# A change to a kernel

A Trainium2 kernel in Tile for eight cores. Each change is traced through the code before it is run; then its result is given, and at the end why.

## The inputs

From the reference program:

~~~python
kernel_name = 'mk_decoder_preln_d1_seqx_r8_41138e'
~~~

The reference program's inputs, by name, type and shape, before any split over the cores:

~~~text
x: bfloat16 [32, 64, 512]
ctx_1024: bfloat16 [32, 64, 128]
mask_SxS2_ff0: bfloat16 [64, 64]
L0_attn_in_proj_w: bfloat16 [18560, 512]
L0_attn_conv_w: bfloat16 [10240, 1, 4]
L0_attn_conv_b: bfloat16 [10240]
L0_attn_dt_bias: bfloat16 [128]
L0_attn_A_log: bfloat16 [128]
L0_attn_D: bfloat16 [128]
L0_attn_norm_w: bfloat16 [8192]
L0_attn_out_w: bfloat16 [512, 8192]
L0_ffn_A: bfloat16 [4, 16, 512]
L0_ffn_B: bfloat16 [4, 512, 16]
L0_ffn_Wr: bfloat16 [4, 512]
~~~

## The kernel

This version passes the check below.

~~~python
import concourse.bass as bass
from concourse import mybir
from concourse.masks import make_identity
AF = mybir.ActivationFunctionType
ALU = mybir.AluOpType
AX = mybir.AxisListType
BF = mybir.dt.bfloat16
F32 = mybir.dt.float32
CORES = ("core_a", "core_b", "hbm")
GROUPS = [list(range(8))]
EPS = 1e-5
def input_shard_spec():
    return {
        "x": (CORES, None, None),
        "ctx_1024": (CORES, None, None),
        "L0_attn_dt_bias": (CORES,),
        "L0_attn_A_log": (CORES,),
        "L0_attn_D": (CORES,),
        "L0_attn_norm_w": (CORES,),
        "L0_attn_out_w": (None, CORES),
    }
def kernel(tc, ins, outs):
    nc = tc.nc
    out = outs[0]
    x_in = ins["x"]
    w_in = ins["L0_attn_in_proj_w"]
    cw_in = ins["L0_attn_conv_w"]
    cb_in = ins["L0_attn_conv_b"]
    V, S, G, T = nc.vector, nc.scalar, nc.gpsimd, nc.tensor
    from contextlib import ExitStack
    with ExitStack() as es:
        cst = es.enter_context(tc.sbuf_pool(name="cst", bufs=1))
        wk = es.enter_context(tc.sbuf_pool(name="wk", bufs=2))
        prt = es.enter_context(tc.sbuf_pool(name="prt", bufs=1))
        raw_es = ExitStack()
        raw = raw_es.enter_context(tc.sbuf_pool(name="raw", bufs=1))
        pp = es.enter_context(tc.psum_pool(name="pp", bufs=2))
        def psA(shape, dt=F32, name="psA"):
            return pp.tile(shape, dt, tag="A", bufs=2, name=name)
        def psS(shape, dt=F32, name="psS"):
            return pp.tile(shape, dt, tag="S", bufs=2, name=name)
        x_raw = cst.tile([128, 2, 512], BF, name="x_raw")
        for q in range(2):
            (nc.sync if q == 0 else nc.scalar).dma_start(out=x_raw[:, q, :], in_=x_in[2 * q:2 * q + 2, :, :].rearrange("s t c -> (s t) c"))
        pid = nc.sync.partition_id()
        w_raw = raw.tile([128, 18, 512], BF, name="w_raw")
        part0 = prt.tile([128, 8, 512], BF, name="part0")
        wdt_raw = part0[0:16, 0, :]
        cw = cst.tile([128, 10, 4], BF, name="cw")
        cbBC = cst.tile([128, 2], BF, name="cbBC")
        ow_raw = w_raw[:, 8:16, :].rearrange("p (k a) h -> p k (a h)", a=2)
        nc.sync.dma_start(out=w_raw[:, 16, :], in_=w_in[bass.ds(pid * 128 + 16384, 128), :])
        nc.sync.dma_start(out=w_raw[:, 17, :], in_=w_in[bass.ds(pid * 128 + 17408, 128), :])
        wx = w_in[bass.ds(pid * 1024 + 8192, 1024), :].rearrange("(c p) h -> p c h", p=128)
        wz = w_in[bass.ds(pid * 1024, 1024), :].rearrange("(c p) h -> p c h", p=128)
        nc.sync.dma_start(out=w_raw[:, 8:12, :], in_=wx[:, 0:4, :])
        nc.sync.dma_start(out=wdt_raw, in_=w_in[bass.ds(pid * 16 + 18432, 16), :])
        nc.sync.dma_start(out=cw[:, 8, :], in_=cw_in[bass.ds(pid * 128 + 8192, 128), :, :].rearrange("p o k -> p (o k)"))
        nc.sync.dma_start(out=cw[:, 9, :], in_=cw_in[bass.ds(pid * 128 + 9216, 128), :, :].rearrange("p o k -> p (o k)"))
        nc.sync.dma_start(out=cbBC[:, 0:1], in_=cb_in[bass.ds(pid * 128 + 8192, 128)].unsqueeze(1))
        nc.sync.dma_start(out=cbBC[:, 1:2], in_=cb_in[bass.ds(pid * 128 + 9216, 128)].unsqueeze(1))
        cbx = cst.tile([128, 8, 64], BF, name="cbx")
        V.memset(cbx[:], 0.0)
        dtb = cst.tile([128, 16], BF, name="dtb")
        alog = cst.tile([128, 16], BF, name="alog")
        dsk = cst.tile([128, 8], BF, name="dsk")
        for t_, nm in ((alog, "L0_attn_A_log"), (dtb, "L0_attn_dt_bias")):
            S.dma_start(out=t_[:], in_=ins[nm][:].unsqueeze(0).broadcast_to([128, 16]))
        for hh in range(2):
            S.dma_start(out=dsk[64 * hh:64 * hh + 64, :], in_=ins["L0_attn_D"][8 * hh:8 * hh + 8].unsqueeze(0).broadcast_to([64, 8]))
        nw = cst.tile([128, 8], BF, name="nw")
        cbT = cst.tile([128, 8], BF, name="cbT")
        ctxr = cst.tile([128, 4, 128], BF, name="ctxr")
        msk = cst.tile([128, 64], BF, name="msk")
        fa = cst.tile([68, 512], BF, name="fa")
        fb = cst.tile([128, 4, 4, 16], BF, name="fb")
        ident = cst.tile([128, 128], BF, name="ident")
        make_identity(nc, ident[:])
        mhalf = cst.tile([128, 1], F32, name="mhalf")
        pmh = cst.tile([128, 2], F32, name="pmh")
        G.memset(pmh[:, 0:1], -0.5)
        G.memset(pmh[:, 1:2], 0.5)
        G.memset(mhalf[:], -0.5)
        trig = cst.tile([128, 128], BF, name="trig")
        G.memset(trig[:], 1.0)
        G.affine_select(out=trig[:], in_=trig[:], pattern=[[-1, 128]], compare_op=ALU.is_gt, fill=0.0, base=0, channel_multiplier=1)
        G.memset(trig[64:128, 0:64], 0.0)
        tri = cst.tile([128, 64], BF, name="tri")
        G.memset(tri[:], 1.0)
        for r in range(2):
            G.affine_select(out=tri[64 * r:64 * r + 64, :], in_=tri[64 * r:64 * r + 64, :], pattern=[[1, 64]],
                            compare_op=ALU.is_ge, fill=0.0, base=0, channel_multiplier=-1)
        onez = cst.tile([128, 64], BF, name="onez")
        G.memset(onez[:], 0.0)
        for r in range(2):
            G.memset(onez[64 * r:64 * r + 1, :], 1.0)
        XP, BP = [], []
        for b in range(2):
            t_ = cst.tile([128, 8, 8, 67], BF, name=f"xp{b}")
            G.memset(t_[:, :, :, 0:3], 0.0)
            XP.append(t_)
            t2 = cst.tile([128, 2, 8, 67], BF, name=f"bp{b}")
            G.memset(t2[:, :, :, 0:3], 0.0)
            BP.append(t2)
        es.enter_context(tc.manual_schedule(engines={mybir.EngineType.PE, mybir.EngineType.Activation, mybir.EngineType.DVE, mybir.EngineType.SP}))
        Aneg = cst.tile([128, 16], F32, name="Aneg")
        dum = cst.tile([128, 1], F32, name="dum")
        def ln_stats(src, n=128, st=None):
            mv = wk.tile([n, 2], F32, tag="ln_mv", name="ln_mv")
            rs = wk.tile([n, 1], F32, tag="ln_rs", name="ln_rs")
            if st is None:
                st = wk.tile([n, 6], F32, tag="ln_st", name="ln_st")
                V.bn_stats(st[:], src)
            V.bn_aggr(mv[:], st[:])
            V.tensor_scalar(rs[:], mv[:, 1:2], EPS, None, op0=ALU.add)
            G.tensor_tensor(rs[:], rs[:], mhalf[0:n, :], op=ALU.pow)
            return mv, rs
        def ln_apply(src, dst, mv, rs):
            V.tensor_scalar(dst, src, mv[:, 0:1], rs[:, 0:1], op0=ALU.subtract, op1=ALU.mult)
        xn = [part0[:, 1, :], w_raw[:, 16, :]]
        snd = [part0[:, 2, :].rearrange("p (a k t) -> p a k t", a=2, t=64), w_raw[:, 17, :].rearrange("p (a k t) -> p a k t", a=2, t=64)]
        xT = [cst.tile([128, 8, 4, 64], BF, name=f"xT{q}") for q in range(4)]
        S.activation(dum[:], mhalf[:], AF.Exp)
        S.activation(Aneg[:], alog[:], AF.Exp)
        S.activation(dum[:], mhalf[:], AF.Softplus)
        WT = cst.tile([128, 4, 18, 128], BF, name="WT")
        WdT = cst.tile([128, 4, 16], BF, name="WdT")
        npr = [0]
        def warm0(n, w, mov):
            wt = psA([64, 512], F32, name="wt")
            for _ in range(n):
                T.matmul(wt[:], w, mov, start=True, stop=True)
        warm0(8, cbx[:, 0, :], cbx[:].rearrange("p c d -> p (c d)"))
        def wprep(c):
            tp = pp.tile([128, 4, 128], BF, tag=("S", "E")[npr[0] // 2 % 2], bufs=2, name="tp")
            for k in range(4):
                T.transpose(tp[:, k, :], w_raw[:, c, 128 * k:128 * k + 128], ident[:])
            if npr[0] % 2:
                S.copy(WT[:, :, c, :], tp[:])
            else:
                V.tensor_copy(WT[:, :, c, :], tp[:])
            npr[0] += 1
        def ln_own(pc):
            ln_apply(x_raw[:, pc, :], xn[pc], *ln_stats(x_raw[:, pc, :]))
        def send_own(pc):
            tp = psA([128, 4, 128], BF, name="tp")
            for k in range(4):
                T.transpose(tp[:, k, :], xn[pc][:, 128 * k:128 * k + 128], ident[:])
            for hf in range(2):
                V.tensor_copy(snd[pc][:, hf], tp[:, :, 64 * hf:64 * hf + 64])
            if pc == 0:
                V.memset(w_raw[0:1, 12:16, 0:1], 0.0)
            with tc.collective(replica_groups=GROUPS, shared_outs=[xT[2 * pc][:], xT[2 * pc + 1][:]], sems=2) as cc:
                inc = [cc.remote_dma_broadcast_einops(
                    xT[2 * pc + hf][:].rearrange("p r k t -> p r (k t)"), snd[pc][:, hf].rearrange("p k t -> p (k t)"),
                    remote_sem=cc.sems[hf], repeat="R p c -> S p R c") for hf in range(2)]
                for hf in range(2):
                    cc.wait_inc(cc.sems[hf], inc[hf], acquire=[xT[2 * pc + hf][:]])
        ln_own(0)
        send_own(0)
        st_own1 = ln_stats(x_raw[:, 1, :])
        nc.sync.dma_start(out=w_raw[:, 12:16, :], in_=wx[:, 4:8, :])
        nc.sync.dma_start(out=cw[:, 0:8, :], in_=cw_in[bass.ds(pid * 1024, 1024), :, :].rearrange("(c p) o k -> p c (o k)", p=128))
        for r in range(2):
            nc.sync.dma_start(out=cbx[64 * r:64 * r + 1, :, :],
                              in_=cb_in[bass.ds(pid * 1024, 1024)].rearrange("(c r d) -> r c d", r=2, d=64)[r:r + 1])
        nc.sync.dma_start(out=cbT[:], in_=cb_in[bass.ds(pid * 1024, 1024)].rearrange("(c p) -> p c", p=128))
        nc.sync.dma_start(out=w_raw[:, 0:8, :], in_=wz)
        nc.sync.dma_start(out=nw[:], in_=ins["L0_attn_norm_w"][:].rearrange("(c p) -> p c", p=128))
        I2 = cst.tile([128, 64], BF, name="I2")
        V.tensor_tensor(I2[:], ident[:, 0:64], ident[:, 64:128], op=ALU.add)
        I4 = cst.tile([128, 32], BF, name="I4")
        V.tensor_tensor(I4[:], I2[:, 0:32], I2[:, 32:64], op=ALU.add)
        V.tensor_scalar(Aneg[:], Aneg[:], -1.0, None, op0=ALU.mult)
        wprep(16)
        wprep(17)
        warm0(4, ident[:, 0:64], w_raw[:, 16, :])
        wprep(8)
        wprep(9)
        wprep(10)
        tp = psA([128, 4, 16], BF, name="tpd")
        for k in range(4):
            T.transpose(tp[:, k, :], part0[0:16, 0, 128 * k:128 * k + 128], ident[0:16, 0:16])
        V.tensor_copy(WdT[:], tp[:])
        dts = [cst.tile([128, 8, 2, 8], F32, name=f"dt2{pc}") for pc in range(2)]
        dAs = [cst.tile([128, 8, 16], BF, name=f"dA{pc}") for pc in range(2)]
        def dtcalc(pc):
            pd = psS([128, 8, 16], F32, name="pd")
            for t in range(8):
                if t == 4:
                    yield
                for k in range(4):
                    for a in range(2):
                        T.matmul(pd[64 * a:64 * a + 64, t, :], xT[2 * pc + t // 4][:, 2 * (t % 4) + a, k, :], WdT[:, k, :],
                                 start=(k == 0), stop=(k == 3), skip_group_check=True)
            v = wk.tile([128, 8, 16], F32, name="dtv", bufs=1)
            V.tensor_tensor(v[:], pd[:], dtb[:].unsqueeze(1).broadcast_to([128, 8, 16]), op=ALU.add)
            dt = wk.tile([128, 8, 16], F32, name="dt", bufs=1)
            S.activation(dt[:], v[:], AF.Softplus)
            if pc == 0:
                S.activation(dum[:], mhalf[:], AF.Exp)
            if pc == 0:
                for r in range(2):
                    V.memset(ctxr[64 * r:64 * r + 1, :, 0:1], 0.0)
            if pc == 1:
                yield
            V.tensor_tensor(dAs[pc][:], dt[:], Aneg[:].unsqueeze(1).broadcast_to([128, 8, 16]), op=ALU.mult)
            for hh, s in ((0, 0), (0, 1), (1, 0), (1, 1)):
                if True:
                    nc.sync.dma_start(out=dts[pc][64 * hh:64 * hh + 64, :, s, :], in_=dt[64 * s:64 * s + 64, :, 8 * hh:8 * hh + 8])
        cwf = cst.tile([128, 2, 4], F32, name="cwf")
        V.tensor_copy(cwf[:], cw[:, 8:10, :])
        cbf = cst.tile([128, 2], F32, name="cbf")
        DI = cst.tile([128, 8, 64], BF, name="DI")
        G.tensor_tensor(DI[:], I2[:].unsqueeze(1).broadcast_to([128, 8, 64]),
                        dsk[:].unsqueeze(2).broadcast_to([128, 8, 64]), op=ALU.mult)
        dgx = cst.tile([128, 4, 8, 64], BF, name="dgx")
        for k in range(4):
            G.tensor_tensor(dgx[:, k], I2[:].unsqueeze(1).broadcast_to([128, 8, 64]),
                            cw[:, 0:8, k].unsqueeze(2).broadcast_to([128, 8, 64]), op=ALU.mult)
        triE = cst.tile([128, 64, 8], BF, name="triE")
        V.tensor_copy(triE[:], tri[:].unsqueeze(2).broadcast_to([128, 64, 8]))
        OWT = cst.tile([128, 8, 4, 128], BF, name="OWT")
        nwf = cst.tile([128, 8], F32, name="nwf")
        cwx = cst.tile([128, 8, 4], F32, name="cwx")
        cbTf = cst.tile([128, 8], F32, name="cbTf")
        NOFF = (2, 4, 3, 3)
        UP = [cst.tile([128, (6, 8)[b], 8, 64], BF, name=f"up{b}") for b in range(2)]
        def owprep():
            for c in range(8):
                tp = psS([128, 4, 128], BF, name="tp")
                for k in range(4):
                    T.transpose(tp[:, k, :], ow_raw[:, k, 128 * c:128 * c + 128], ident[:])
                S.activation(OWT[:, c], tp[:], AF.Copy, scale=nwf[:, c:c + 1])
                yield
        bd = cst.tile([128, 4], BF, name="bd")
        msk4d = cst.tile([128, 64], BF, name="msk4d")
        kT = w_raw[:, 4:6, :].rearrange("p a (b t) -> p (a b) t", t=64)
        Kb = cst.tile([128, 16, 4, 64], BF, name="Kb")
        Vb = cst.tile([128, 32, 2, 17], BF, name="Vb")
        fAT = cst.tile([128, 4, 68], BF, name="fAT")
        fBT = cst.tile([64, 4, 128], BF, name="fBT")
        crep = w_raw[0:64, 0:4, :].rearrange("p a (b c d) -> p (a b) c d", c=4, d=16)
        nident = cst.tile([128, 128], BF, name="nident")
        ones = raw.tile([128, 128], BF, name="ones")
        nsA = cst.tile([128, 68], F32, name="nsA")
        def attn_consts():
            V.tensor_scalar(nident[:], ident[:], -1.0, None, op0=ALU.mult)
            V.memset(ones[:], 1.0)
            for r in range(2):
                G.memset(bd[64 * r:64 * r + 64, :], 1.0)
                G.affine_select(out=bd[64 * r:64 * r + 64, :], in_=bd[64 * r:64 * r + 64, :], pattern=[[-16, 4]], compare_op=ALU.is_ge, fill=0.0, base=0, channel_multiplier=1)
                G.affine_select(out=bd[64 * r:64 * r + 64, :], in_=bd[64 * r:64 * r + 64, :], pattern=[[16, 4]], compare_op=ALU.is_ge, fill=0.0, base=15, channel_multiplier=-1)
            V.memset(Vb[:], 0.0)
            for r in range(2):
                G.tensor_copy(Vb[64 * r:64 * r + 64, :, r, 0:16], ctxr[64 * r:64 * r + 64].rearrange("p s (g d) -> p (s g) d", d=16))
                G.memset(Vb[64 * r:64 * r + 64, :, r, 16:17], 1.0)
            V.tensor_scalar(msk4d[:], msk[:], 4.0, None, op0=ALU.mult)
            yield
            crepf = w_raw[0:64, 0:4, :].rearrange("p a h -> p (a h)")
            for s in range(4):
                tp = psS([128, 4, 64], F32, name="tpk")
                for ct in range(4):
                    o_ = (s * 4 + ct) * 128
                    T.matmul(tp[:, ct, :], crepf[:, o_:o_ + 128], ident[0:64, 0:64], start=True, stop=True)
                V.tensor_copy(kT[:, 4 * s:4 * s + 4, :], tp[:])
                G.tensor_tensor(Kb[:, 4 * s:4 * s + 4], kT[:, 4 * s:4 * s + 4, :].unsqueeze(2).broadcast_to([128, 4, 4, 64]),
                                bd[:].unsqueeze(1).unsqueeze(3).broadcast_to([128, 4, 4, 64]), op=ALU.mult)
                yield
            tp = psS([128, 4, 68], BF, name="tpf")
            for k in range(4):
                T.transpose(tp[:, k, :], fa[:, 128 * k:128 * k + 128], ident[0:68, 0:68])
            V.tensor_copy(fAT[:], tp[:])
            yield
            tp = psS([64, 4, 128], BF, name="tpf2")
            for k in range(4):
                T.transpose(tp[:, k, :], fb[:, k].rearrange("p e r -> p (e r)"), ident[:])
            V.tensor_scalar(fBT[:], tp[:], 2.0, None, op0=ALU.mult)
            tp = psS([128, 68], F32, name="tps")
            for k in range(4):
                T.matmul(tp[:], ones[:], fAT[:, k, :], start=(k == 0), stop=(k == 3))
            V.tensor_scalar(nsA[:], tp[:], -1.0, None, op0=ALU.mult)
            yield
        part = [part0, None]
        ev = [None, None]
        partA, recv = [None], [None]
        class Q:
            pass
        def mkq(qi):
            q = Q()
            q.pc, q.hf = qi // 2, qi % 2
            q.rhs = lambda k: xT[qi][:, :, k, :]
            q.xp, q.bp, q.up = XP[qi % 2], BP[qi % 2], UP[qi % 2]
            q.noff = NOFF[qi]
            q.t0 = (0, 0, 0, 0) if qi else (1, 2)
            q.qi = qi
            q.dt = dts[q.pc][:, 4 * q.hf:4 * q.hf + 4]
            q.dA = dAs[q.pc][:, 4 * q.hf:4 * q.hf + 4]
            q.bc = wk.tile([128, 2, 512], BF, name="bc")
            q.sz = wk.tile([128, 8, 512], BF, name="sz", bufs=1)
            q.xs = wk.tile([128, 4, 1024], BF, name="xs", bufs=1)
            q.L = [None] * 4
            q.cv = [None] * 4
            q.rh = [None] * 4
            q.odd = lambda t: t % 2 == 1
            q.py = [None] * 4
            q.ycv = ((1, 3), (1, 3), (1,), ())[qi]
            q.xac = [None] * 8
            q.g = [None] * 4
            return q
        def inproj(q, c):
            ps = psA([128, 512], F32, name="pin")
            for k in range(4):
                T.matmul(ps[:], WT[:, k, c, :], q.rhs(k), start=(k == 0), stop=(k == 3))
            return ps
        def do_bc(q, b):
            ps = inproj(q, 16 + b)
            S.copy(q.bp[:, b, :, 3:67], ps[:].rearrange("p (s t) -> p s t", t=64))
        def bcconv(q):
            q.ac = [wk.tile([128, 8, 64], F32, name="bcac", bufs=2) for _ in range(2)]
            for b in range(2):
                ac = q.ac[b]
                V.tensor_scalar(ac[:], q.bp[:, b, :, 0:64], cwf[:, b, 0:1], None, op0=ALU.mult)
                yield
                for k in range(1, 4):
                    V.scalar_tensor_tensor(ac[:], q.bp[:, b, :, k:k + 64], cwf[:, b, k:k + 1], ac[:], op0=ALU.mult, op1=ALU.add)
                    yield
        def do_bcsilu(q):
            for b in range(2):
                S.activation(q.bc[:, b, :], q.ac[b][:].rearrange("p s t -> p (s t)"), AF.Silu, bias=cbf[:, b:b + 1])
        def do_x(q, c, v=False, dx=False):
            dx = dx or q.qi == 0
            ps = inproj(q, 8 + c)
            (V.tensor_copy if v else S.copy)(q.xp[:, c, :, 3:67], ps[:].rearrange("p (s t) -> p s t", t=64))
            if c % 4 < q.noff:
                if not dx:
                    ac = q.xac[c] = wk.tile([128, 8, 64], F32, name="xac", bufs=3)
                    S.activation(ac[:], ps[:].rearrange("p (s t) -> p s t", t=64), AF.Identity, bias=cbTf[:, c:c + 1], scale=cwx[:, c, 3:4])
        def xconv(q, c):
            xadd(q, c)
            b = 2 * q.t0[c % 4]
            for k in range(3):
                dst = q.up[:, 2 * (c % 4) + c // 4, b:] if k == 2 else q.xac[c][:, b:]
                V.scalar_tensor_tensor(dst, q.xp[:, c, b:, k:k + 64], cwx[:, c, k:k + 1], q.xac[c][:, b:], op0=ALU.mult, op1=ALU.add)
                yield
        def xadd(q, c):
            if q.xac[c] is None:
                ac = q.xac[c] = wk.tile([128, 8, 64], F32, name="xac", bufs=3)
                V.tensor_scalar(ac[:, 2 * q.t0[c % 4]:], q.xp[:, c, 2 * q.t0[c % 4]:, 3:67], cwx[:, c, 3:4], cbTf[:, c:c + 1], op0=ALU.mult, op1=ALU.add)
        def do_z(q, c):
            ps = inproj(q, c)
            S.activation(q.sz[:, c, :], ps[:], AF.Silu)
        def do_rh(q, t):
            rh = wk.tile([128, 2, 64, 8], BF, name="rh", bufs=4)
            (G if q.qi % 2 else V).tensor_tensor(rh[:], triE[:].unsqueeze(1).broadcast_to([128, 2, 64, 8]), q.dA[:, t].rearrange("p (a h) -> p a h", a=2).unsqueeze(2).broadcast_to([128, 2, 64, 8]), op=ALU.mult)
            q.rh[t] = rh
        def do_e(q, t):
            rh = q.rh[t]
            cv = t == 0 or (q.qi == 0 and t == 3)
            e1 = q.qi == 0 and t == 1
            L = wk.tile([128, 2, 8, 64], BF, name="L", bufs=6)
            pe = [pp.tile([128, 64, 8], F32, tag=(f"cv{s}" if cv else "E" if t == 2 or e1 else "S"), bufs=(1 if cv else 2), name="pe") for s in range(2)]
            for hh in range(2):
                for s in range(2):
                    sl = slice(64 * s, 64 * s + 64)
                    T.matmul(pe[s][64 * hh:64 * hh + 64], trig[sl, sl], rh[sl, hh], start=True, stop=True, skip_group_check=True)
            for s in range(2):
                S.activation(L[:, s], pe[s][:].rearrange("p i h -> p h i"), AF.Exp)
            q.L[t] = L
        def do_ldt(q, t):
            L = q.L[t]
            G.tensor_tensor(L[:], L[:], q.dt[:, t].unsqueeze(3).broadcast_to([128, 2, 8, 64]), op=ALU.mult)
        def do_cb(q, t):
            pcb = psS([128, 2, 64], F32, name="pcb")
            for s in range(2):
                o_ = t * 128 + s * 64
                for hh in range(2):
                    T.matmul(pcb[64 * hh:64 * hh + 64, s, :], q.bc[:, 0, o_:o_ + 64], q.bc[:, 1, o_:o_ + 64], start=True, stop=True, skip_group_check=True)
            cbm = wk.tile([128, 2, 64], BF, name="cbm")
            V.tensor_tensor(cbm[:], pcb[:], tri[:].unsqueeze(1).broadcast_to([128, 2, 64]), op=ALU.mult)
            L = q.L[t]
            V.tensor_tensor(L[:], L[:], cbm[:].unsqueeze(2).broadcast_to([128, 2, 8, 64]), op=ALU.mult)
            (V if q.qi == 3 and t == 3 else G).tensor_tensor(L[:], L[:], DI[:].unsqueeze(1).broadcast_to([128, 2, 8, 64]), op=ALU.add)
        def do_conv(q, t, s):
            noff = sum(t >= v for v in q.t0[:q.noff])
            if s == 0:
                q.cv[t] = [pp.tile([128, 512], F32, tag=(f"cv{r}" if q.odd(t) else "E"), bufs=(1 if q.odd(t) else 2), name=f"cv{r}") for r in range(2)]
                for c, s_ in [(c, s_) for s_ in range(2) for c in range(noff)]:
                    for r in range(2):
                        for hh in range(2):
                            o_ = 256 * s_ + 64 * c
                            T.matmul(q.cv[t][r][64 * hh:64 * hh + 64, o_:o_ + 64], q.up[64 * r:64 * r + 64, 2 * c + hh, 2 * t + s_, :],
                                     I2[64 * r:64 * r + 64, :], start=True, stop=True, skip_group_check=True)
                for hh in range(2 if noff < 4 else 0):
                    for r in range(2):
                        T.matmul(q.cv[t][r][64 * hh:64 * hh + 64, :].rearrange("p (s c d) -> p s c d", s=2, d=64)[:, :, noff:], onez[64 * r:64 * r + 64, :],
                                 cbx[64 * r:64 * r + 64, 4 * hh + noff:4 * hh + 4, :].unsqueeze(1).broadcast_to([64, 2, 4 - noff, 64]),
                                 start=True, stop=False, skip_group_check=True)
            pc_ = q.cv[t]
            for c in range(noff, 4):
                for k in range(4):
                    for r in range(2):
                        for hh in range(2):
                            o_ = 256 * s + 64 * c
                            T.matmul(pc_[r][64 * hh:64 * hh + 64, o_:o_ + 64],
                                     q.xp[64 * r:64 * r + 64, 4 * hh + c, 2 * t + s, k:k + 64],
                                     dgx[64 * r:64 * r + 64, k, 4 * hh + c, :], start=False, stop=(k == 3), skip_group_check=True)
            if s == 1:
                for r in range(2):
                    S.activation(q.xs[:, t].rearrange("p (c r d) -> p r c d", r=2, d=64)[:, r],
                                 pc_[r][:].rearrange("p (c d) -> p c d", d=64), AF.Silu)
        def do_y(q, t, gate=True):
            cvt = t in q.ycv
            py = q.py[t] = [pp.tile([128, 4, 128], F32, tag=(f"cv{hh}" if cvt else "S" if q.qi == 3 and t == 1 else "E"), bufs=(1 if cvt else 2), name="py") for hh in range(2)]
            L = q.L[t]
            for s in range(2):
                for c in range(4):
                    for hh in range(2):
                        for r in range(2):
                            sl = slice(64 * hh, 64 * hh + 64)
                            o_ = ((s * 4 + c) * 2 + r) * 64
                            T.matmul(py[hh][64 * r:64 * r + 64, c, 64 * s:64 * s + 64], q.xs[sl, t, o_:o_ + 64], L[sl, s, 2 * c + r, :],
                                     start=True, stop=True, skip_group_check=True)
            if gate:
                do_g(q, t)
        def do_g(q, t):
            py = q.py[t]
            g = wk.tile([128, 8, 128], BF, name="g")
            o_ = t * 128
            for hh in range(2):
                V.tensor_tensor(g[:, 4 * hh:4 * hh + 4, :], py[hh][:], q.sz[:, 4 * hh:4 * hh + 4, o_:o_ + 128], op=ALU.mult)
            q.g[t] = g
        def out_gen(q, t, pgt="S"):
            g = q.g[t]
            pg = pp.tile([128, 32], F32, tag=pgt, bufs=(1 if pgt == "cv0" else 2), name="pg")
            for c in range(8):
                for j in range(4):
                    T.matmul(pg[32 * j:32 * j + 32, :], g[:, c, 32 * j:32 * j + 32], g[:, c, 32 * j:32 * j + 32],
                             start=(c == 0), stop=(c == 7), tile_position=(0, 32 * j), skip_group_check=True)
            dsc = wk.tile([128, 32], BF, name="dsc")
            ss = wk.tile([128, 1], F32, name="ss")
            V.scalar_tensor_tensor(dsc[:], pg[:], 1.0, I4[:], op0=ALU.mult, op1=ALU.mult, accum_out=ss[:])
            V.tensor_scalar(ss[:], ss[:], 1.0 / 1024, EPS, op0=ALU.mult, op1=ALU.add)
            G.tensor_tensor(ss[:], ss[:], mhalf[:], op=ALU.pow)
            yield
            sp = q.pc == 1 and q.hf == 1 and t == 3
            po = [psA([128, 512], F32, name="po")]
            if sp:
                po.append(psS([128, 256], F32, name="po"))
            for h in range(len(po)):
                for c in range(8):
                    if sp:
                        T.matmul(po[h][:, 0:256], g[:, c, :], OWT[:, c].rearrange("p k m -> p (k m)")[:, 256 * h:256 * h + 256], start=(c == 0), stop=(c == 7))
                    else:
                        T.matmul(po[h][:], g[:, c, :], OWT[:, c].rearrange("p k m -> p (k m)"), start=(c == 0), stop=(c == 7))
                    if c == 3 and h == 0:
                        yield
            yield
            if q.pc == 0 or q.hf == 0:
                for a in range(2):
                    S.activation(part[q.pc][64 * q.hf:64 * q.hf + 64, 2 * t + a, :], po[0][64 * a:64 * a + 64, :], AF.Copy, scale=ss[64 * a:64 * a + 64, 0:1])
            else:
                for h in range(2):
                    for a in range(2):
                        src = po[h][64 * a:64 * a + 64, 0:256] if sp else po[0][64 * a:64 * a + 64, 256 * h:256 * h + 256]
                        dst = partA[0][64 * h:64 * h + 64, 2 * t + a, :]
                        if t == 2:
                            V.tensor_scalar(dst, src, ss[64 * a:64 * a + 64, 0:1], None, op0=ALU.mult)
                        else:
                            S.activation(dst, src, AF.Copy, scale=ss[64 * a:64 * a + 64, 0:1])
            yield
        def do_out(q, t):
            for _ in out_gen(q, t, "S" if t else "cv0" if q.ycv else "E"):
                pass
        reds = [None, None]
        def rscat(pc, sl=slice(0, 128)):
            if reds[pc] is None:
                reds[pc] = wk.tile([128, 512], BF, name="red", bufs=2)
            red = reds[pc][sl]
            src = part[pc][sl]
            with tc.collective(replica_groups=GROUPS, shared_outs=[red], shared_ins=[src], sems=1) as cc:
                inc = cc.remote_dma_broadcast_einops(red, src, remote_sem=cc.sems[0],
                                                     reduce="R p S c -> S p c", op=ALU.add)
                cc.wait_inc(cc.sems[0], inc, acquire=[red], acquire_for_writing=[src])
        WARM = [3, 5, 2]
        def warm(n):
            if n:
                wt = psS([128, 512], F32, name="wt")
            for _ in range(n):
                T.matmul(wt[:], ident[:], OWT[:, 0].rearrange("p k m -> p (k m)"), start=True, stop=True)
        def tail(pc, last):
            red = reds[pc]
            x1 = wk.tile([128, 512], F32, name="x1", bufs=1)
            if not last:
                V.tensor_tensor(x1[:], red[:], x_raw[:, pc, :], op=ALU.add)
            else:
                px = [pp.tile([128, 256], F32, tag="E", bufs=2, name="px") for _ in range(2)]
                for h in range(2):
                    cs = slice(256 * h, 256 * h + 256)
                    T.matmul(px[h][:], ident[:], x_raw[:, 1, cs], start=True, stop=False, skip_group_check=True)
                    T.matmul(px[h][0:64], ident[0:64, 0:64], red[0:64, cs], start=False, stop=True, skip_group_check=True)
                warm(WARM[0])
                for h in range(2):
                    for R in range(8):
                        hl = slice(64 * h, 64 * h + 64)
                        T.matmul(px[h][64:128], ident[hl, hl], recv[0][hl, R, :], start=False, stop=(R == 7), skip_group_check=True)
                warm(WARM[1])
            qn = wk.tile([128, 512], BF, name="qn", bufs=1)
            scl = wk.tile([128, 2], F32, name="scl", bufs=1)
            if not last:
                st = ln_stats(x1[:])
                ln_apply(x1[:], qn[:], *st)
            else:
                st = wk.tile([128, 2, 6], F32, name="st1", bufs=1)
                mv = wk.tile([128, 2], F32, tag="ln_mv", name="ln_mv")
                for h in range(2):
                    V.bn_stats(st[:, h, :], px[h][:])
                V.bn_aggr(mv[:], st[:])
                for h in range(2):
                    V.tensor_scalar(qn[:, 256 * h:256 * h + 256], px[h][:], mv[:, 0:1], None, op0=ALU.subtract)
                V.tensor_scalar(scl[:], mv[:, 1:2].broadcast_to([128, 2]), EPS, None, op0=ALU.add)
                for h in range(2):
                    S.copy(x1[:, 256 * h:256 * h + 256], px[h][:])
                G.tensor_tensor(scl[:], scl[:], pmh[:], op=ALU.pow)
                istd = wk.tile([128, 128], BF, name="istd", bufs=1)
            x2 = wk.tile([128, 512], F32, name="x2", bufs=1)
            x2b = wk.tile([128, 512], BF, name="x2b", bufs=1)
            st2 = wk.tile([128, 2, 6], F32, name="st2", bufs=1)
            t72 = wk.tile([128, 72], F32, name="t72", bufs=1)
            V.memset(t72[:, 68:72], -1e30)
            yield
            tq = psS([128, 4, 128], BF, name="tq")
            for k in range(4):
                T.transpose(tq[:, k, :], qn[:, 128 * k:128 * k + 128], ident[:])
            qT = wk.tile([128, 4, 128], BF, name="qT", bufs=1)
            (V.tensor_copy if last else S.copy)(qT[:], tq[:])
            if last:
                warm(WARM[2])
                V.tensor_scalar(istd[:], ident[:], scl[:, 1:2], None, op0=ALU.mult)
                V.tensor_scalar(scl[:, 0:1], scl[:, 0:1], 0.25, None, op0=ALU.mult)
            yield
            scp, prs, pTs, pv = [None] * 4, [None] * 4, [None] * 4, [None] * 2
            def sc_one(ct):
                ps = [psS([128, 4, 64], name=f"sc{r}") for r in range(2)]
                for r in range(2):
                    T.matmul(ps[r][:], ident[:], msk4d[:].unsqueeze(1).broadcast_to([128, 4, 64]), start=True, stop=False, skip_group_check=True)
                for s in range(2):
                    for r in range(2):
                        sl = slice(64 * s, 64 * s + 64)
                        T.matmul(ps[r][sl], qT[64 * r:64 * r + 64, ct, sl], Kb[64 * r:64 * r + 64, (2 * pc + s) * 4 + ct], start=False, stop=False, skip_group_check=True)
                mx = wk.tile([128, 8], BF, name="mx")
                for r in range(2):
                    V.tensor_reduce(mx[:, 4 * r:4 * r + 4], ps[r][:], axis=AX.X, op=ALU.max)
                scp[ct] = (ps, mx)
            def sub_one(ct):
                ps, mx = scp[ct]
                pr = wk.tile([128, 512], BF, name="pr")
                for r in range(2):
                    T.matmul(ps[r][:], nident[:], mx[:, 4 * r:4 * r + 4].unsqueeze(2).broadcast_to([128, 4, 64]), start=False, stop=True, skip_group_check=True)
                for r in range(2):
                    S.activation(pr[:, 256 * r:256 * r + 256], ps[r][:].rearrange("p h t -> p (h t)"), AF.Exp, scale=0.25)
                prs[ct] = pr
            def sc(ct):
                if not last:
                    return sc_one(ct)
                tags, nb = (("S", "S"), 2) if not last or ct == 2 else (("E", "E"), 2) if ct == 1 else (("cv0", "cv1"), 1)
                ps = [pp.tile([128, 4, 64], F32, tag=tags[r], bufs=nb, name=f"sc{r}") for r in range(2)]
                def msk_mm(start, stop):
                    for r in range(2):
                        T.matmul(ps[r][:], istd[:], msk4d[:].unsqueeze(1).broadcast_to([128, 4, 64]), start=start, stop=stop, skip_group_check=True)
                for s in range(2):
                    for r in range(2):
                        sl = slice(64 * s, 64 * s + 64)
                        T.matmul(ps[r][sl], qT[64 * r:64 * r + 64, ct, sl], Kb[64 * r:64 * r + 64, (2 * pc + s) * 4 + ct], start=True, stop=False, skip_group_check=True)
                msk_mm(False, False)
                mx = wk.tile([128, 8], BF, name="mx")
                for r in range(2):
                    V.tensor_reduce(mx[:, 4 * r:4 * r + 4], ps[r][:], axis=AX.X, op=ALU.max)
                scp[ct] = (ps, mx)
            def sub(ct):
                if not last:
                    return sub_one(ct)
                ps, mx = scp[ct]
                pr = wk.tile([128, 512], BF, name="pr")
                for r in range(2):
                    T.matmul(ps[r][:], nident[:], mx[:, 4 * r:4 * r + 4].unsqueeze(2).broadcast_to([128, 4, 64]), start=False, stop=True, skip_group_check=True)
                for r in range(2):
                    S.activation(pr[:, 256 * r:256 * r + 256], ps[r][:].rearrange("p h t -> p (h t)"), AF.Exp, scale=scl[:, 0:1])
                prs[ct] = pr
            def tr(ct):
                tpp = psA([128, 4, 128], BF, name="tpp")
                for j in range(4):
                    T.transpose(tpp[:, j, :], prs[ct][:, 128 * j:128 * j + 128], ident[:])
                pT = wk.tile([128, 4, 128], BF, name="pT")
                (S.copy if not last or ct >= 2 else V.tensor_copy)(pT[:], tpp[:])
                pTs[ct] = pT
            def av(ct):
                if ct % 2 == 0:
                    pv[ct // 2] = pp.tile([128, 16, 17], F32, tag="E", bufs=2, name="pv") if last else pp.tile([128, 16, 17], F32, tag="cv1", bufs=1, name="pv")
                for j in range(4):
                    hp = (ct % 2) * 4 + j
                    gidx = 2 * ct + j // 2
                    for s in range(2):
                        T.matmul(pv[ct // 2][64 * s:64 * s + 64, 2 * hp:2 * hp + 2, :], pTs[ct][:, j, 64 * s:64 * s + 64],
                                 Vb[:, (2 * pc + s) * 8 + gidx], start=True, stop=True, skip_group_check=True)
            rcs, obs = [None] * 2, [None] * 2
            def n1(b):
                rc = wk.tile([128, 16], F32, name="rc")
                V.reciprocal(rc[:], pv[b][:, :, 16])
                ob = wk.tile([128, 16, 16], F32, name="ob", bufs=2)
                V.tensor_tensor(ob[:], pv[b][:, :, 0:16], rc[:].unsqueeze(2).broadcast_to([128, 16, 16]), op=ALU.mult)
                obs[b] = ob
            def n2(b):
                hs_ = slice(256 * b, 256 * b + 256)
                V.tensor_tensor(x2b[:, hs_], obs[b][:].rearrange("p h d -> p (h d)"), x1[:, hs_], op=ALU.add)
                V.bn_stats(st2[:, b, :], x2b[:, hs_])
            def n4(b):
                hs_ = slice(256 * b, 256 * b + 256)
                (V if last else G).tensor_tensor(x2[:, hs_], obs[b][:].rearrange("p h d -> p (h d)"), x1[:, hs_], op=ALU.add)
            fT = wk.tile([128, 4, 128], BF, name="fT", bufs=1)
            def n3(b):
                tq = (psA if last else psS)([128, 2, 128], BF, name="tqf")
                for k in range(2):
                    o_ = 128 * (2 * b + k)
                    T.transpose(tq[:, k, :], x2b[:, o_:o_ + 128], ident[:])
                (S.copy if last else V.tensor_copy)(fT[:, 2 * b:2 * b + 2, :], tq[:])
            seq = ([[(sc, 0)], [(sc, 1)], [(sub, 0)], [(sc, 2)], [(sub, 1)], [(tr, 0)], [(sub, 2)], [(sc, 3)], [(tr, 1)], [(av, 0)],
                    [(sub, 3)], [(tr, 2)], [(av, 1)], [(tr, 3), (n1, 0)], [(n2, 0), (av, 2)], [(n3, 0), (av, 3)], [(n1, 1), (n2, 1)]] if last else
                   [[(sc, 0)], [(sub, 0)], [(sc, 1), (tr, 0)], [(sub, 1), (av, 0)], [(sc, 2), (tr, 1)], [(sub, 2), (av, 1), (n1, 0)],
                    [(sc, 3), (tr, 2), (n2, 0)], [(sub, 3), (av, 2), (n4, 0)], [(tr, 3), (n3, 0)], [(av, 3), (n1, 1), (n2, 1)]])
            for i, st_ in enumerate(seq):
                if i:
                    yield
                for f_, ct in st_:
                    f_(ct)
            mv = wk.tile([128, 2], F32, tag="ln_mv", name="mv2")
            V.bn_aggr(mv[:], st2[:])
            rs = wk.tile([128, 1], F32, tag="ln_rs", name="rs2")
            V.tensor_scalar(rs[:], mv[:, 1:2], EPS, None, op0=ALU.add)
            G.tensor_tensor(rs[:], rs[:], mhalf[:], op=ALU.pow)
            yield
            n3(1)
            yield
            pm = psS([128, 68], F32, name="pm")
            for k in range(4):
                T.matmul(pm[:], fT[:, k, :], fAT[:, k, :], start=(k == 0), stop=(k == 3))
            V.scalar_tensor_tensor(t72[:, 0:68], nsA[:], mv[:, 0:1], pm[:], op0=ALU.mult, op1=ALU.add)
            lg = t72[:, 64:68]
            m8 = wk.tile([128, 8], F32, name="m8")
            V.max(m8[:], t72[:, 64:72])
            hr = wk.tile([128, 1], F32, name="hr")
            V.tensor_scalar(hr[:], rs[:], -0.5, None, op0=ALU.mult)
            hs = wk.tile([128, 1], F32, name="hs")
            V.tensor_scalar(hs[:], m8[:, 0:1], m8[:, 1:2], hr[:, 0:1], op0=ALU.add, op1=ALU.mult)
            th = wk.tile([128, 4], F32, name="th")
            S.activation(th[:], lg, AF.Tanh, bias=hs[:, 0:1], scale=rs[:, 0:1])
            sel = wk.tile([128, 4], F32, name="sel")
            V.tensor_scalar(sel[:], lg, m8[:, 1:2], rs[:, 0:1], op0=ALU.is_ge, op1=ALU.mult)
            if last:
                n4(0)
            V.scalar_tensor_tensor(th[:], th[:], 1.0, sel[:], op0=ALU.add, op1=ALU.mult)
            mg = wk.tile([128, 4, 16], BF, name="mg")
            V.tensor_tensor(mg[:], t72[:, 0:64].rearrange("p (e r) -> p e r", r=16), th[:].unsqueeze(2).broadcast_to([128, 4, 16]), op=ALU.mult)
            n4(1)
            yield
            tm = psS([64, 128], BF, name="tm")
            T.transpose(tm[:], mg[:].rearrange("p e r -> p (e r)"), ident[:])
            mT = wk.tile([64, 128], BF, name="mT")
            V.tensor_copy(mT[:], tm[:])
            yield
            o4 = out[:, :, :].rearrange("(r q s) t c -> q (s t) r c", q=2, s=2)
            nh = 2 if last else 1
            sl = [slice(512 // nh * h, 512 // nh * (h + 1)) for h in range(nh)]
            x3 = [wk.tile([128, 512 // nh], BF, name=f"x3{pc}{h}", bufs=1) for h in range(nh)]
            for h in range(nh):
                pdl = (psA if h else psS)([128, 512 // nh], F32, name="pdl")
                T.matmul(pdl[:], mT[:], fBT[:].rearrange("p k m -> p (k m)")[:, sl[h]], start=True, stop=True)
                V.tensor_tensor(x3[h][:], pdl[:], x2[:, sl[h]], op=ALU.add)
            with tc.collective(replica_groups=GROUPS, shared_outs=[ev[pc][:, :, sl[h]] for h in range(nh)], sems=nh) as cc:
                inc = [cc.remote_dma_broadcast_einops(ev[pc][:, :, sl[h]], x3[h][:], remote_sem=cc.sems[h], repeat="R p c -> S p R c") for h in range(nh)]
                for h in range(nh):
                    cc.wait_inc(cc.sems[h], inc[h], acquire=[ev[pc][:, :, sl[h]]])
            for h in range(nh):
                (nc.sync if h == 0 else nc.scalar).dma_start(out=o4[pc][:, :, sl[h]], in_=ev[pc][:, :, sl[h]])
        def step_all(gen):
            for _ in gen:
                pass
        def step(gen, n=1):
            for _ in range(n):
                if gen is not None:
                    next(gen, None)
        XSL = (0, 1, 3, 4, 5)
        def phase_b(q, qn, side=None, tl=None):
            bg = qn.bg = bcconv(qn)
            xo = [0, 4, 1, 5, 2, 6, 3, 7]
            def dv():
                for c in xo[0:2 * qn.noff]:
                    yield from xconv(qn, c)
            qn.dv = dv()
            for h in range(8):
                t, s = h // 2, h % 2
                do_conv(q, t, s)
                do_z(q, h)
                if h == 0:
                    do_bcsilu(q)
                step(side)
                step(bg, (0, 0, 0, 1, 1, 1, 2, 1)[h])
                if 1 <= h <= 4:
                    do_cb(q, h - 1)
                if h in (2, 4):
                    do_bc(qn, h // 2 - 1)
                if h in XSL:
                    do_x(qn, xo[XSL.index(h)], dx=(h == 0))
                    if h == 0:
                        xadd(qn, xo[0])
                if (h <= 3 if qn.qi % 2 else 3 <= h <= 6):
                    do_rh(qn, h if qn.qi % 2 else h - 3)
                step(qn.dv, (0, 2, 3, 3, 3, 2, 2, 0)[h] if qn.noff == 4 else (0, 2, 2, 2, 2, 2, 1, 0)[h])
                step(tl)
            S.activation(dum[:], mhalf[:], AF.Exp)
            do_x(qn, xo[5], dx=(qn.qi != 2))
            do_e(qn, 0)
            do_ldt(qn, 0)
            step(side)
            do_y(q, 0)
            do_x(qn, xo[6], v=(qn.qi != 3), dx=True)
            do_e(qn, 1)
            do_ldt(qn, 1)
            step(side)
            do_x(qn, xo[7], dx=True)
            do_y(q, 1)
            step(qn.dv, 2)
            do_e(qn, 2)
            step(side)
            step(qn.dv)
            do_e(qn, 3)
            step(tl)
        def phase_a(q, qn, mid=None):
            do_out(q, 0)
            do_ldt(qn, 2)
            if qn.noff == 4:
                step(qn.dv, 2)
            step(mid)
            do_y(q, 2)
            do_out(q, 1)
            do_ldt(qn, 3)
            step(qn.dv, 2)
            if qn.noff < 4:
                step(qn.bg, 1)
            step(mid)
            do_y(q, 3)
            S.activation(dum[:], mhalf[:], AF.Silu)
            do_out(q, 2)
            step(qn.dv, 9)
            if qn.noff < 4:
                step(qn.bg, 1)
            do_out(q, 3)
            step(qn.bg, 9)
            step(mid)
        q0 = mkq(0)
        do_bc(q0, 0)
        do_bc(q0, 1)
        wprep(11)
        step_all(dtcalc(0))
        ln_apply(x_raw[:, 1, :], xn[1], *st_own1)
        for r in range(2):
            nc.sync.dma_start(out=ctxr[64 * r:64 * r + 64], in_=ins["ctx_1024"][:, :, :].rearrange("s t c -> t s c"))
        for r in range(2):
            nc.sync.dma_start(out=msk[64 * r:64 * r + 64], in_=ins["mask_SxS2_ff0"][:, :])
        nc.sync.dma_start(out=fa[0:64, :], in_=ins["L0_ffn_A"][:, :, :].rearrange("e r f -> (e r) f"))
        nc.sync.dma_start(out=fa[64:68, :], in_=ins["L0_ffn_Wr"][:, :])
        for e in range(4):
            nc.sync.dma_start(out=fb[:, :, e, :], in_=ins["L0_ffn_B"][e].rearrange("(c p) r -> p c r", p=128))
        V.tensor_copy(cbf[:], cbBC[:])
        bg = bcconv(q0)
        def dv0_():
            for c in (0, 4, 1, 5, 2, 6)[0:2 * q0.noff]:
                yield from xconv(q0, c)
        dv0 = dv0_()
        for c in range(8):
            if c == 2:
                V.tensor_copy(cwx[:], cw[:, 0:8, :])
                V.tensor_copy(cbTf[:], cbT[:])
            if c == 0:
                do_rh(q0, 0)
            do_x(q0, c, v=(c == 0))
            step(bg)
            if c % 2 == 0 and c > 0:
                do_rh(q0, c // 2)
            step(dv0, (0, 0, 0, 0, 1, 1, 1, 0)[c])
            if c < 4:
                wprep(12 + c)
            else:
                wprep(2 * c - 8)
                wprep(2 * c - 7)
            if c % 2 == 1:
                do_e(q0, c // 2)
                do_ldt(q0, c // 2)
            if c == 4:
                nc.sync.dma_start(out=ow_raw, in_=ins["L0_attn_out_w"][:, :].rearrange("(c p) k -> p c k", p=128))
            if c == 5:
                send_own(1)
        step(bg, 9)
        V.tensor_copy(nwf[:], nw[:])
        step(dv0, 24)
        G.tensor_copy(crep, ctxr[0:64].rearrange("p s (g d) -> p (s g) d", d=16).unsqueeze(2).broadcast_to([64, 32, 4, 16]))
        pman = tc.manual_schedule(engines={mybir.EngineType.Pool})
        pman.__enter__()
        q1 = mkq(1)
        ow = owprep()
        phase_b(q0, q1, side=ow)
        step(ow, 9)
        phase_a(q0, q1, mid=dtcalc(1))
        rscat(0, slice(0, 64))
        q2 = mkq(2)
        ac = attn_consts()
        phase_b(q1, q2, side=ac)
        step(ac, 9)
        raw_es.close()
        late = es.enter_context(tc.sbuf_pool(name="late", bufs=1, reuse_waits="tile"))
        part[1] = late.tile([128, 8, 512], BF, name="part1")
        partA[0] = late.tile([128, 8, 256], BF, name="partA")
        recv[0] = late.tile([128, 8, 256], BF, name="recv")
        for i in range(2):
            ev[i] = part[i]
        phase_a(q1, q2)
        rscat(0, slice(64, 128))
        q3 = mkq(3)
        tg = tail(0, False)
        def tg_pre():
            for _ in range(2):
                yield
            next(tg)
            for _ in range(4):
                yield
            next(tg)
            yield
        phase_b(q2, q3, tl=tg_pre())
        og = [out_gen(q2, t, "cv0") for t in range(4)]
        sched = [0, 0, 0, "t", "Y2", 1, "t", 0, "d", 1, "t", "d", "d", 1, "t", 1, "Y3", 2, "t", "d", 2, "t", "d", 2, "t", "d", 3, "t", 2, "d", 3, "t", 3, "t", 3]
        for it in sched:
            if it == "t":
                step(tg)
            elif it in ("Y2", "Y3"):
                do_ldt(q3, int(it[1]))
                do_y(q2, int(it[1]))
            elif it == "d":
                if next(q3.dv, True):
                    step(q3.bg)
            else:
                step(og[it])
        S.activation(dum[:], mhalf[:], AF.Silu)
        step(q3.dv, 9)
        step(q3.bg, 9)
        pman.__exit__(None, None, None)
        rscat(1, slice(0, 64))
        do_conv(q3, 0, 0)
        do_z(q3, 0)
        do_conv(q3, 0, 1)
        do_z(q3, 1)
        do_bcsilu(q3)
        step(tg)
        do_conv(q3, 1, 0)
        do_z(q3, 2)
        step(tg)
        do_conv(q3, 1, 1)
        do_z(q3, 3)
        do_cb(q3, 0)
        do_conv(q3, 2, 0)
        step(tg)
        do_cb(q3, 1)
        do_z(q3, 4)
        step(tg)
        do_conv(q3, 2, 1)
        do_z(q3, 5)
        step(tg)
        do_cb(q3, 2)
        do_z(q3, 6)
        step(tg)
        do_y(q3, 0, gate=False)
        do_z(q3, 7)
        do_g(q3, 0)
        do_conv(q3, 3, 0)
        do_conv(q3, 3, 1)
        do_y(q3, 1)
        do_out(q3, 0)
        do_cb(q3, 3)
        do_y(q3, 2)
        do_out(q3, 1)
        do_y(q3, 3)
        og = [out_gen(q3, 2), out_gen(q3, 3)]
        step(og[0], 2)
        step(og[1])
        step(og[0], 2)
        step(og[1], 3)
        with tc.collective(replica_groups=GROUPS, shared_outs=[recv[0][64 * h:64 * h + 64] for h in range(2)], sems=2) as cc:
            inc = [cc.remote_dma_broadcast_einops(recv[0][64 * h:64 * h + 64], partA[0][64 * h:64 * h + 64], remote_sem=cc.sems[h],
                                                  rearrange="R p S c -> S p R c") for h in range(2)]
            for h in range(2):
                cc.wait_inc(cc.sems[h], inc[h], acquire=[recv[0][64 * h:64 * h + 64]])
        step(tg, 30)
        for _ in tail(1, True):
            pass
~~~

## The check

Each version is built for the chip and then run in the instruction-level simulator with its race detector on. The run must end, and the outputs must be finite and agree with the reference within bounds. A version can fail by a data race, a semaphore race, a deadlock, NaN or inf, wrong values, a read of memory that it has not written, or a refusal by the build. The simulator fills memory that was never written with NaN and refuses most reads of bytes that still belong to an earlier tile. Tile gives a tile its slot at its first write; tiles of one tag take their slots in the order in which the code first writes them, while other ready work may be reordered; a deadlock over slots is found when the kernel is built. The race detector takes semaphore waits and drains, with what follows from them, as order. Queue order serves between TensorE's matmuls and transposes, except in the row-tile case below; on another engine it does not order a compute instruction's write after an earlier compute instruction's read, whatever the distance. It also counts as data races, when nothing orders them, two engines on one PSUM bank and 32-partition quadrant, reads included; two matmuls from different row tiles of one tiling mode into one bank and quadrant; and two Pool instructions in which different Q7 cores both read or both write the same 16 partitions, the cores being counted from each operand's start partition. A wait on an engine's compute instruction covers its earlier compute instructions. Most reads of SBUF or PSUM bytes last written under another tensor's name are refused, padding included.

## Change 1, to the kernel above

~~~diff
--- before.py
+++ after.py
@@ -294,6 +294,7 @@
             q.noff = NOFF[qi]
             q.t0 = (0, 0, 0, 0) if qi else (1, 2)
             q.qi = qi
+            q.pcs = ((), (2,), (2,), (2,))[qi]
             q.dt = dts[q.pc][:, 4 * q.hf:4 * q.hf + 4]
             q.dA = dAs[q.pc][:, 4 * q.hf:4 * q.hf + 4]
             q.bc = wk.tile([128, 2, 512], BF, name="bc")
@@ -336,6 +337,12 @@
                 if not dx:
                     ac = q.xac[c] = wk.tile([128, 8, 64], F32, name="xac", bufs=3)
                     S.activation(ac[:], ps[:].rearrange("p (s t) -> p s t", t=64), AF.Identity, bias=cbTf[:, c:c + 1], scale=cwx[:, c, 3:4])
+        def xconvp(q, c):
+            ac = q.xac[c]
+            for k in range(3):
+                tm_ = wk.tile([128, 8, 64], BF, name="xtm", bufs=1)
+                G.tensor_tensor(tm_[:], q.xp[:, c, :, k:k + 64], cw[:, c, k:k + 1].unsqueeze(1).broadcast_to([128, 8, 64]), op=ALU.mult)
+                G.tensor_tensor(q.up[:, 2 * (c % 4) + c // 4] if k == 2 else ac[:], tm_[:], ac[:], op=ALU.add)
         def xconv(q, c):
             xadd(q, c)
             b = 2 * q.t0[c % 4]
@@ -695,6 +702,8 @@
             xo = [0, 4, 1, 5, 2, 6, 3, 7]
             def dv():
                 for c in xo[0:2 * qn.noff]:
+                    if c in qn.pcs:
+                        continue
                     yield from xconv(qn, c)
             qn.dv = dv()
             for h in range(8):
@@ -717,6 +726,8 @@
                     do_rh(qn, h if qn.qi % 2 else h - 3)
                 step(qn.dv, (0, 2, 3, 3, 3, 2, 2, 0)[h] if qn.noff == 4 else (0, 2, 2, 2, 2, 2, 1, 0)[h])
                 step(tl)
+            for c in qn.pcs:
+                xconvp(qn, c)
             S.activation(dum[:], mhalf[:], AF.Exp)
             do_x(qn, xo[5], dx=(qn.qi != 2))
             do_e(qn, 0)
@@ -734,6 +745,9 @@
             step(side)
             step(qn.dv)
             do_e(qn, 3)
+            for c in xo[6:2 * qn.noff]:
+                ac = qn.xac[c] = wk.tile([128, 8, 64], F32, name="xac", bufs=3)
+                S.activation(ac[:], qn.xp[:, c, :, 3:67], AF.Identity, bias=cbTf[:, c:c + 1], scale=cwx[:, c, 3:4])
             step(tl)
         def phase_a(q, qn, mid=None):
             do_out(q, 0)
~~~

### Trace

1. The diff, hunk by hunk.
 - `mkq`: new `q.pcs`, empty for q0 and `(2,)` for q1, q2, q3.
 - New `xconvp`: Pool multiplies and adds over `q.xp[:, c]`, `cw`, a new `wk` tile `xtm` (BF [128, 8, 64], bufs=1), `q.xac[c]` and `q.up`.
 - `dv()`: skips any c in `qn.pcs`.
 - After the eight-trip loop of `phase_b`: `xconvp(qn, c)` for c = 2.
 - At the end of `phase_b`: for c in `xo[6:2 * qn.noff]`, a new `xac` tile (bufs=3) written by ScalarE from `qn.xp[:, c, :, 3:67]`.
 No PSUM tag and no hand-written semaphore is touched.

2. Space for `xtm`: 8·64·2 = 1024 bytes per partition. The total in bytes, with 32-byte padding, is as follows.
 - `cst`: 6880 up to `onez`, 17152 for the xp tiles, 4288 for bp, 96 for Aneg and dum, 16384 for xT, 18432 for WT, 128 for WdT, 192 for I2 and I4, 1024 for dts, 512 for dAs, 64 for cwf and cbf, 6144 for DI, dgx and triE, 8192 for OWT, 192 for nwf, cwx and cbTf, 14336 for UP, and 12640 for the attention tiles. This is 106656.
 - `prt` is 8192. `raw` is 18432 + 256 = 18688, and `late` (16384) opens only after `raw` closes.
 - `wk` comes to about 77632 before the change.
 The sum is 211168, and 212192 with `xtm`. The Trainium skill's SBUF page leaves about 208 KiB, or 212992. It fits by some 800 bytes, on the assumption that `make_identity` allocates nothing.

3. Operands of `xconvp`. All are SBUF tiles starting at partition 0, so Pool has no PSUM operand. `cw[:, c, k:k + 1].unsqueeze(1).broadcast_to([128, 8, 64])` has shape [128, 1, 1] before the broadcast, which is legal. `cw[:, 0:8]` is loaded well before and is already read by the `dgx` loop. Successive Pool instructions in `xconvp` use the same start partition, so no two different Q7 cores both read or both write the same 16 partitions. Reuse of `xtm` across k is a slot handover that Tile orders. Nothing fails here.

4. Who writes `q.xac[2]` before `xconvp` reads it? `XSL = (0, 1, 3, 4, 5)` with `xo = [0, 4, 1, 5, 2, 6, 3, 7]` gives `do_x` for 0, 4, 1, 5, 2 at h = 0, 1, 3, 4, 5. At h = 5, c = 2 is called with `dx=False`, and 2 < noff for q1 (4), q2 (3) and q3 (3), so `S.activation(ac[:], ...)` writes `xac[2]`. `xconvp` comes after the loop, so it has its accumulator. The result goes to `q.up[:, 4]`, the index that `2 * (c % 4) + c // 4` gives in `xconv` as well. This closes on `if c % 4 < q.noff:`.

5. The skip in `dv()` changes what each step of the generator does. Each `xconv` yields three times, and `step(qn.dv, n)` advances n yields. For q1 (noff 4) the counts are `(0, 2, 3, 3, 3, 2, 2, 0)`, with running totals 0, 2, 5, 8, 11, 13, 15, 15.
 - Before the change, the channel order was 0, 4, 1, 5, 2, 6, 3, 7. Steps 1 to 12 covered 0, 4, 1, 5, and steps 13 to 15 covered c = 2, starting at h = 5 just after `do_x(qn, 2)`. That was exactly in time.
 - After the change the order is 0, 4, 1, 5, 6, 3, 7. Step 13, at h = 5, now enters `xconv(q, 6)`.

6. Is `xp[:, 6]` written by then? `do_x(qn, xo[5], dx=(qn.qi != 2))`, with xo[5] = 6, stands after the loop and after the new `xconvp` call. At h = 5 it has not been issued. Python calls `xadd(q, 6)` first. `q.xac[6]` is None, so it allocates a tile and issues `V.tensor_scalar(..., q.xp[:, c, 2 * q.t0[c % 4]:, 3:67], cwx[:, c, 3:4], ...)`. For q1, `t0` is `(0, 0, 0, 0) if qi`, so all eight sequences are read at columns 3 to 66.

7. Could an earlier quarter have left data there? `q.xp` is `XP[qi % 2]`, so q1 uses `XP[1]`. q0 uses `XP[0]`, and q3 comes later. The only prior write to `XP[1][:, 6]` is `G.memset(t_[:, :, :, 0:3], 0.0)`, which covers columns 0 to 2. Columns 3 to 66 of channel block 6 have no writer at all before this read, and `xp1` is a `cst` tile (bufs=1) with no second owner.

8. Can scheduling rescue it? VectorE and ScalarE are both under `tc.manual_schedule`. Tile's dependencies follow the order in which the code traces accesses, so the later `S.copy`/`V.tensor_copy` into `q.xp[:, 6, :, 3:67]` becomes a write after this read, and it is held behind it. The read therefore precedes the data on every schedule. The three `scalar_tensor_tensor` calls of steps 13 to 15 also read `xp[:, 6, :, k:k + 64]` too early. Their result goes to `up[:, 5]`, and nothing recomputes it because `do_x` for 6 has `dx=True` in q1.

9. Slots of `xac` in q1: first writes go 0, 4, 1, 5, 2, 6, then 3, then the new 3 and 7. When 6 is allocated at step 13, 0, 4, 1 and 5 have had their last `xconv` step traced, so only 2 holds a slot. Tile 3 follows after 6 ends at step 15. Its first write waits at most for work already traced. No cycle closes, so the build does not stop on it.

10. The last added loop. For q1 `xo[6:8]` is 3 and 7. The post-loop `step(qn.dv, 2)` and `step(qn.dv)` now already finish c = 3, so the new `xac[3]` is written and never read. It is wasted but harmless. `xac[7]` is written after `do_x(qn, xo[7])` and used in `phase_a`. For q2 and q3 `xo[6:6]` is empty.

11. q2 and q3: the counts `(0, 2, 2, 2, 2, 2, 1, 0)` give 11 steps in the loop, still inside c = 5. Step 13 enters c = 6 only after the post-loop `do_x(qn, xo[5])`, so these quarters are in order. The fault belongs to q1 alone.

12. Weighing. The certain fault is in `phase_b(q0, q1)`: skipping c = 2 pulls channel block 6 forward by three steps, ahead of its `do_x`. VectorE reads `XP[1][:, 6, :, 3:67]`, which nothing has written. The simulator holds NaN there, so NaN would follow into `up` and the outputs, but the unwritten read itself comes first. Space is tight but fits, and no slot cycle or race precedes it. The forecast is a read of never-written memory, with NaN as the nearest alternative name for the same event.

Verdict before the run: it reads memory that it has not written, or goes out of bounds (chance of passing: 3 in 100).

### Result

The version read memory that it had not written, or went out of bounds.

~~~text
concourse.bass_interp.WorkerFailure: Worker process crashed during simulation: 1 (exit code 1), 3 (exit code 1), 5 (exit code 1)
Worker 1 raised RuntimeError: Attempt to read data for sbuf tensor xp1_167 (id: 29) accessed memory that's uninitialized
(The other workers' errors are in this exception's `raised`, and on stderr.)
~~~

## Trying a fix

Steps 5 to 8 find it: `xp1_167` is `XP[1]`, first read for q1 when the thirteenth advance of `qn.dv`, at h = 5, enters channel 6. A repair must keep the loop's advances at 12 until `do_x` has written channel 6.

~~~diff
--- before.py
+++ after.py
@@ -725,5 +725,5 @@
                 if (h <= 3 if qn.qi % 2 else 3 <= h <= 6):
                     do_rh(qn, h if qn.qi % 2 else h - 3)
-                step(qn.dv, (0, 2, 3, 3, 3, 2, 2, 0)[h] if qn.noff == 4 else (0, 2, 2, 2, 2, 2, 1, 0)[h])
+                step(qn.dv, (0, 2, 3, 3, 3, 1, 0, 0)[h] if qn.noff == 4 else (0, 2, 2, 2, 2, 2, 1, 0)[h])
                 step(tl)
             for c in qn.pcs:
~~~

The loop now ends at 12 advances, after channel 5. The three later ones cover channel 6 behind its `do_x`, and the added `xac` tiles then serve 3 and 7, whose six advances fit in `phase_a`. At most three `xac` tiles are live, and every slot's last use is traced before reuse. The remaining risk is the Pool path: bfloat16 rounding in `xtm`, or a race the first failure hid. Both look small. Chance of passing: 88 in 100.

The patched version passed the check.

The run confirms the cure: channel 6 is now read behind its `do_x`, and the Pool path passes within the bounds. "`XP[1]`, first read for q1 when the thirteenth advance" is too wide: `xadd` reads its channel 0 at h = 0. "A repair must" is too strong, as an earlier `do_x` for 6 was another place. Three VectorE advances lose their place beside the loop's last trips; the patched version was not run on a chip.

## Why change 1 failed

The rule comes from the check: a version can fail by a read of memory that it has not written. Tile keeps a read and a later write in the order of the code and cannot supply a producer that stands behind its reader. Before the change, channel 2 took three advances between 5 and 6, so 6 began at the sixteenth, after the loop.

By the code, a chip would be harmed too (not run): `up[:, 5]` would be computed from stale SBUF bytes, and nothing recomputes it.

The trace in hindsight. Steps 5 and 6 decided it, and steps 7 and 8 closed the two ways out, an earlier writer and a reordering. One reason in step 8 is wrong: `dx=True` does not decide whether `up[:, 5]` is recomputed. `do_x` never writes `up`; only `xconv` or `xconvp` does, and neither visits channel 6 a second time.

Step 2 rested on an unseen point, that `make_identity` allocates nothing; the failing run had reached simulation, so the build accepted the space and the slots of step 9. The patched version also keeps `xconvp` and the new ScalarE loop, so steps 3 and 4 hold as far as this check goes. There c = 3 starts in `phase_a` and reads the new `xac[3]`, so the unread write of step 10 is not tested by that run.

To carry over. When a change drops an item from a generator that is advanced by fixed step counts, recount which item each step now reaches and check that its producer is issued before that step.
